# A change to a kernel

A Trainium2 kernel in raw Bass. Each change is traced through the code before it is run; then its result is given, and at the end why.

## The inputs

From the reference program:

~~~python
kernel_name = 'mk_seq_preln_d1_jaxref_r8_daf3a8'
~~~

The reference program's inputs, by name, type and shape:

~~~text
L0_attn_x: float32 [1, 2048, 256]
L0_attn_global_tokens: float32 [1, 16, 256]
L0_attn_ln_scale: float32 [256]
L0_attn_ln_bias: float32 [256]
L0_attn_Wq: float32 [256, 256]
L0_attn_Wk: float32 [256, 256]
L0_attn_Wv: float32 [256, 256]
L0_attn_Wo: float32 [256, 256]
L0_ffn_gate_w: float32 [64, 256]
L0_ffn_w_gate: float32 [64, 176, 256]
L0_ffn_w_up: float32 [64, 176, 256]
L0_ffn_w_down: float32 [64, 256, 176]
L0_ffn_sh_gate: float32 [352, 256]
L0_ffn_sh_up: float32 [352, 256]
L0_ffn_sh_down: float32 [256, 352]
~~~

## The kernel

This version passes the check below. Parts that the changes do not touch are left out, as marked.

~~~python
from contextlib import ExitStack
import concourse.bass as bass
from concourse import mybir
F32 = mybir.dt.float32
BF16 = mybir.dt.bfloat16
I32 = mybir.dt.int32
U32 = mybir.dt.uint32
ALU = mybir.AluOpType
ACT = mybir.ActivationFunctionType
AX = mybir.AxisListType
P = 128
T, D = 2048, 256
NT = T // P
DC = D // P
H, HD, G, WIN = 16, 16, 16, 32
BLK = 64
NB = P // BLK
WK = WIN + BLK
NK = WK + G
RG = 4
NJ = H // RG
HV = HD + 1
EX, TOPK, F, FS = 64, 6, 176, 352
CAP = 2 * ((T * TOPK + EX - 1) // EX)
MAIN = 256
TPE = CAP // P
FT = F - P
W1C = 2 * P + 64 + FT
META = D
ROW = 272
ZW = 2176
LN_EPS = 1e-5
SM_SCALE = float(HD) ** -0.5
NEG = -1e30
BIG = 1 << 15
UN = 4
SG = 512
class Step:
    def __init__(self, off, i=None, coef=0):
        self.off, self.i, self.coef = off, i, coef
    def __add__(self, n):
        return Step(self.off + n, self.i, self.coef)
    def __sub__(self, n):
        return self + -n
    def times(self, per, n=0):
        const = per * self.off + n
        return const if self.i is None else self.i * (per * self.coef) + const
    def turn(self, per, n=0, ring=UN):
        const = per * (self.off // ring) + n
        return const if self.i is None else self.i * (per * self.coef // ring) + const
    @property
    def slot(self):
        return self.off % UN
    @property
    def odd(self):
        return self.off % 2
    def first(self, n=1):
        return self.i is None and self.off < n
def build(nc, x, glob, ln_s, ln_b, wq, wk, wv, wo, gate, w1, w2, shg, shu, shd, out):
    rows = nc.dram_tensor("expert_rows", (EX * CAP, ROW), F32, kind="Internal").ap()
    acc_a = nc.dram_tensor("acc_a", (T + CAP, D), F32, kind="Internal").ap()
    acc_b = nc.dram_tensor("acc_b", (T + CAP, D), F32, kind="Internal").ap()
    with ExitStack() as ctx:
        def sb(name, shape, dt=F32):
            return ctx.enter_context(nc.sbuf_tensor(name, shape, dt))
        def sem(name):
            return ctx.enter_context(nc.semaphore(name))
        def sem2(name, n=2):
            return [sem(f"{name}{j}") for j in range(n)]
        PS = ctx.enter_context(nc.psum_tensor("PS", [P, 8, 512], F32))
        passed = sem("passed")
        def hold(e, sm, value):
            e.wait_ge(sm, value)
            if not isinstance(value, int):
                e.sem_inc(passed, 1)
        ident = sb("ident", [P, P])
        tri = sb("tri", [P, P], BF16)
        ones = sb("ones", [P, P], BF16)
        mask = sb("mask", [P, 2, NB, NK])
        parity = sb("parity", [P, 2])
        iota_e = sb("iota_e", [P, EX])
        token1 = sb("token1", [P, NT])
        spare1 = sb("spare1", [P, TPE])
        lns = sb("lns", [P, 2, DC])
        gT = sb("gT", [P, DC, G])
        wq_s, wk_s, wv_s, wo_s = (sb(n, [P, DC, D]) for n in ("wq_s", "wk_s", "wv_s", "wo_s"))
        gate_s = sb("gate_s", [P, DC, EX])
        shg_s = sb("shg_s", [P, DC, FS])
        shu_s = sb("shu_s", [P, DC, FS])
        shd_s = sb("shd_s", [P, 3, D])
        XA = sb("XA", [P, NT, D])
        XN = sb("XN", [P, 2, D])
# ... lines 93 to 106 left out
        QT = sb("QT", [P, 2, DC, NB, 2, BLK])
        KW = sb("KW", [P, 2, DC, NB, NK])
        VS = sb("VS", [P, 2, H, HV])
        VW = sb("VW", [P, 2, NB, H, HV])
        SM = sb("SM", [P, 2, H, NK])
        smax = sb("smax", [P, H])
        PT = sb("PT", [P, 2, NJ, P])
        rden = sb("rden", [P, H])
        AO = sb("AO", [P, 2, D])
        AOT = sb("AOT", [P, 2, DC, P])
        X1 = sb("X1", [P, NT, D])
        XR = sb("XR", [P, 2, ROW])
        X2T = sb("X2T", [P, 2, DC, P])
        X2all = sb("X2all", [P, DC, T])
        gmax = sb("gmax", [P, 1])
        gexp = sb("gexp", [P, EX])
        gsum = sb("gsum", [P, 1])
        ginv = sb("ginv", [P, 1])
# ... lines 125 to 129 left out
        hotp = sb("hotp", [P, TOPK, EX])
        M = sb("M", [P, EX], BF16)
        Macc = sb("Macc", [P, EX], BF16)
        place = sb("place", [P, EX])
        over = sb("over", [P, TOPK])
        slotf = sb("slotf", [P, 2, TOPK])
        slot = sb("slot", [P, 2, TOPK], I32)
        cmaxf = sb("cmaxf", [P, 1])
        cmax = sb("cmax", [P, 1], I32)
        SS = sb("SS", [P, 2, SG])
        SH = sb("SH", [P, 3, SG])
        W1 = sb("W1", [P, UN, DC, W1C])
        W2 = sb("W2", [P, UN, 2, D])
        XG = sb("XG", [P, UN, 2, ROW])
        XET = sb("XET", [P, 2, DC, MAIN])
        hit = sb("hit", [P, 2, TOPK])
        wsel = sb("wsel", [P, UN, 2])
        lost = sb("lost", [P, 2])
        dest = sb("dest", [P, UN, 2], I32)
        SL = sb("SL", [P, 2, 2, MAIN])
        HE = sb("HE", [P, 2, 2, MAIN])
        YE = sb("YE", [P, UN, 2, D])
        zero = sb("zero", [P, ZW])
        w_loaded = sem("w_loaded")
        sh_loaded = sem("sh_loaded")
        init_done = sem("init_done")
        dconst = sem("dconst")
        zero_ready, rows_zeroed = sem("zero_ready"), sem2("rows_zeroed", TPE)
        glob_done, glob_evac = sem("glob_done"), sem("glob_evac")
        x_loaded = sem2("x_loaded", 4)
        dve_0 = sem("dve_0")
        dve_b, dve_c, dve_d = sem("dve_b"), sem("dve_c"), sem("dve_d")
        pool_d = sem("pool_d")
        norm_ready = sem("norm_ready")
# ... lines 164 to 173 left out
        aot_done, aot_evac = sem("aot_done"), sem("aot_evac")
        wo_done, x1_ready, x2_ready = sem("wo_done"), sem("x1_ready"), sem("x2_ready")
        x2t_evac = sem("x2t_evac")
        gate_done, gmax_ready, gexp_ready = sem("gate_done"), sem("gmax_ready"), sem("gexp_ready")
        row_ready = sem("row_ready")
        m_ready, pos_done, pos_evac = sem("m_ready"), sem("pos_done"), sem("pos_evac")
        slot_ready, slot_stored = sem("slot_ready"), sem2("slot_stored")
        cnt_done, cmax_ready = sem("cnt_done"), sem("cmax_ready")
        routed = sem("routed")
        sh_done, sh_silu, sh_mul = sem("sh_done"), sem("sh_silu"), sem("sh_mul")
        shd_done, sh_add = sem("shd_done"), sem("sh_add")
        a_ready, b_ready = sem("a_ready"), sem("b_ready")
        ew_loaded = sem2("ew_loaded", UN)
        idx_ready = sem("idx_ready")
# ... lines 188 to 199 left out
        AOT_ps = PS[:, 4, 0:D].rearrange("p (c q) -> p c q", c=DC)
        X2T_ps = PS[:, 4, D:2 * D].rearrange("p (c q) -> p c q", c=DC)
        XT_ps = PS[:, 5, 0:D].rearrange("p (c q) -> p c q", c=DC)
        V_ps = PS[:, 5, D:2 * D]
        O_ps = PS[:, 5, 0:H * HV].rearrange("p (h v) -> p h v", h=H)
        WO_ps = PS[:, 6, 0:D]
        gate_ps = PS[:, 6, D:D + EX]
        pos_ps = PS[:, 6, D + EX:D + 2 * EX]
        cnt_ps = PS[:, 6, D + 2 * EX:D + 3 * EX]
        Q_ps = PS[:, 7, 0:D].rearrange("p (c q) -> p c q", c=DC)
        K_ps = PS[:, 7, D:2 * D].rearrange("p (c q) -> p c q", c=DC)
        def steps(engine, step):
            for j in range(PEEL):
                step(Step(j))
            with engine.Fori(0, (NT - PEEL) // 2) as i:
                step(Step(PEEL, i, 2))
                step(Step(PEEL + 1, i, 2))
            for j in range(3):
                step(Step(NT + j))
        def in_flight(engine, step):
            for j in range(UN):
                step(Step(j))
            with engine.Fori(0, EX // UN - 2) as i:
                for j in range(UN):
                    step(Step(UN + j, i, UN))
            for j in range(UN):
                step(Step(EX - UN + j))
        def has(e):
            return e.i is not None or 0 <= e.off < EX
        def has_a(s):
            return s.i is not None or s.off < NT
        def has_b(s):
            return s.i is not None or 1 <= s.off <= NT
        def has_c(s):
            return s.i is not None or 2 <= s.off <= NT + 1
        def has_d(s):
            return s.i is not None or s.off >= 3
        TAIL = (4, 7)
        NP = 11
        NW = 8
        PEEL = 6
        NBS, NC, ND, NE = 3, 12, 11, 3
        ctx.enter_context(nc.allow_low_precision(reason="whole numbers up to 16"))
        block = ctx.enter_context(nc.Block())
        @block.sync
        def _(sp):
            for q in range(4):
                n = NT // 4
                sp.dma_start(X1[:, q * n:(q + 1) * n, :], x[q * n * P:(q + 1) * n * P, :].rearrange("(t p) d -> p t d", p=P))\
                  .then_inc(x_loaded[q], 16)
            chunk = "(c p) n -> p c n"
            sp.dma_start(lns[:, 0, :], ln_s).then_inc(w_loaded, 16)
# ... lines 252 to 254 left out
            sp.dma_start(shg_s[:, :, :], shg.rearrange(chunk, p=P)).then_inc(sh_loaded, 16)
            def weights(e, j):
                sp.dma_start(W1[:, j], w1[bass.ds(e, 1)].rearrange("e p c n -> p (e c) n")).then_inc(ew_loaded[j], 16)
                sp.dma_start(W2[:, j, 0, :], w2[bass.ds(e, 1), 0:P].rearrange("e p n -> p (e n)")).then_inc(ew_loaded[j], 16)
                sp.dma_start(W2[0:FT, j, 1, :], w2[bass.ds(e, 1), P:F].rearrange("e p n -> p (e n)")).then_inc(ew_loaded[j], 16)
            slots = rows.rearrange("(e t p) r -> e p t r", t=TPE, p=P)
            def expert_rows(e, j, first, nt):
                sp.dma_start(XG[:, j, 0:nt, :], slots[bass.ds(e, 1), :, first:first + nt, :].rearrange("e p t r -> p (e t) r"))\
                  .then_inc(xg_loaded[j], 16)
            sp.wait_ge(dconst, 1)
            for j in range(UN):
                weights(j, j)
            def step(s):
                if has_a(s):
                    hold(sp, v_evac, s.times(1, 1))
                    if not s.first(2):
                        hold(sp, pv_done, s.times(RG, -RG))
                    sp.dma_start(VW[WIN:WK, s.odd, 0], VS[0:BLK, s.odd]).then_inc(vw_loaded[s.odd], 16)
                    sp.dma_start(VW[0:WK, s.odd, 1], VS[BLK - WIN:P, s.odd]).then_inc(vw_loaded[s.odd], 16)
                    if not s.first():
                        sp.dma_start(VW[0:WIN, s.odd, 0], VS[P - WIN:P, 1 - s.odd]).then_inc(vw_loaded[s.odd], 16)
            steps(sp, step)
            n0 = MAIN // P
            sp.wait_ge(routed, 1)
            for j in range(UN):
                expert_rows(j, j, 0, n0)
            for g in range(T // SG):
                n = SG // P
# ... lines 283 to 310 left out
        def _(pe):
            pe.wait_ge(w_loaded, 16 * NW)
            pe.wait_ge(init_done, 1)
            for c in range(DC):
                for d in range(DC):
# ... lines 316 to 321 left out
            def scores(b):
                pe.wait_ge(qk_evac, b.times(1, 1))
                if not b.first():
                    pe.wait_ge(pt_evac, b.times(RG))
                for half in range(2):
                    for c in range(DC):
                        for k in range(NB):
                            for g in (2 * half, 2 * half + 1):
                                r = slice(32 * g, 32 * g + 32)
                                mm = pe.matmul(S_ps[:, g, NB * c + k, :],
                                               QT[r, b.odd, c, k].rearrange("p e q -> p (e q)"),
                                               KW[r, b.odd, c, k, :], start=True, stop=True)
                    mm.then_inc(s_done, 1)
            def step(s):
                a, b, c, d = s, s - 1, s - 2, s - 3
                if has_b(s):
                    scores(b)
                if has_c(s):
                    pe.wait_ge(ao_ready, c.times(1, 1))
                    for k in range(DC):
                        mm = pe.transpose(AOT_ps[:, k, :], AO[:, c.odd, k * P:(k + 1) * P], ident[:, :])
                if has_d(s):
                    pe.wait_ge(x2_ready, d.times(1, 1))
                    for k in range(DC):
                        mm = pe.transpose(X2T_ps[:, k, :], XR[:, d.odd, k * P:(k + 1) * P], ident[:, :])
                if has_c(s) or has_d(s):
                    mm.then_inc(aot_done, 1)
                if has_a(s):
                    pe.wait_ge(xn_ready, a.times(1, 1))
                    if s.first():
                        pe.wait_ge(glob_evac, 1)
                    if not s.first():
                        pe.wait_ge(v_evac, a.times(1))
                    for k in range(DC):
                        mm = pe.transpose(XT_ps[:, k, :], XN[:, a.odd, k * P:(k + 1) * P], ident[:, :])
                    mm.then_inc(xt_done, 1)
                if has_c(s):
                    pe.wait_ge(aot_evac, c.times(1, 1))
                    if not c.first(2):
                        pe.wait_ge(slot_ready, c.times(1, -1))
                    for k in range(DC):
                        mm = pe.matmul(WO_ps, AOT[:, c.odd, k, :], wo_s[:, k, :], start=(k == 0), stop=(k == DC - 1))
                    mm.then_inc(wo_done, 1)
                if has_a(s):
                    pe.wait_ge(xt_evac, a.times(1, 1))
                    if not s.first():
# ... lines 368 to 373 left out
                    mm.then_inc(qk_done, 1)
                    for m in range(DC):
                        mm = pe.matmul(V_ps, xnT[:, a.odd, m, :], wv_s[:, m, :], start=(m == 0), stop=(m == DC - 1))
                    mm.then_inc(v_done, 1)
                if has_d(s):
                    pe.wait_ge(x2t_evac, d.times(1, 1))
                    if has_c(s):
                        pe.wait_ge(x1_ready, c.times(1, 1))
                    else:
                        pe.wait_ge(slot_ready, d.times(1))
                    for k in range(DC):
                        mm = pe.matmul(gate_ps, X2T[:, d.odd, k, :], gate_s[:, k, :], start=(k == 0), stop=(k == DC - 1))
                    mm.then_inc(gate_done, 1)
                if has_b(s):
                    def transposes(n):
                        pe.wait_ge(exp_ready, b.times(RG, 1 + n))
                        for k in range(NJ):
                            mm = pe.transpose(PT_ps[:, n, k, :], SM[:, b.odd, NJ * n + k, :], ident[:, :])
                        mm.then_inc(pt_done, 1)
                    def values(n):
                        pe.wait_ge(pt_evac, b.times(RG, n + 1))
                        if n == 0:
                            lo = 48 * (b.off // 2) + 48 - (0 if b.odd else 16)
                            pe.wait_ge(vw_loaded[b.odd], lo if b.i is None else b.i * 48 + lo)
                            pe.wait_ge(v_evac, min(b.off + 2, NT) if b.i is None else b.times(1, 2))
                        for k in range(DC):
                            for e in range(2):
# ... lines 401 to 410 left out
                if has_d(s):
                    pe.wait_ge(m_ready, d.times(1, 1))
                    pe.wait_ge(gexp_ready, d.times(1, 1))
                    pe.matmul(pos_ps, tri[:, :], M[:, :], start=True, stop=False)
                    pe.matmul(pos_ps, ones[:, :], Macc[:, :], start=False, stop=True).then_inc(pos_done, 1)
            steps(pe, step)
            pe.wait_ge(slot_ready, NT)
            pe.matmul(cnt_ps, ones[:, :], Macc[:, :], start=True, stop=True).then_inc(cnt_done, 1)
            pe.wait_ge(sh_loaded, 16 * 4)
            def shared(g):
                for f in range(3):
                    fw = min(P, FS - f * P)
                    n = 3 * 1
                    if g.first() and f < 2:
                        pass
                    else:
                        pe.wait_ge(sh_mul, g.times(3, f - 1))
                    par = f % 2
                    for u, w in enumerate((shg_s, shu_s)):
                        for d in range(DC):
                            mm = pe.matmul(PS[0:fw, 2 * par + u, :], w[:, d, f * P:f * P + fw],
                                           X2all[:, d, bass.ds(g.times(SG), SG)], start=(d == 0), stop=(d == DC - 1))
                    mm.then_inc(sh_done, 1)
                pe.wait_ge(sh_mul, g.times(3, 3))
                for t in range(SG // P):
                    if not (g.first() and t < 2):
                        pe.wait_ge(sh_add, g.times(SG // P, t - 1))
                    for f in range(3):
                        fw = min(P, FS - f * P)
                        mm = pe.matmul(PS[:, 4 + t % 2, 0:D], SH[0:fw, f, t * P:(t + 1) * P], shd_s[0:fw, f, :],
                                       start=(f == 0), stop=(f == 2))
                    mm.then_inc(shd_done, 1)
# ... lines 443 to 447 left out
            most = pe.value_load(cmax[0:1, 0:1], min_val=0, max_val=T)
            def experts(base, nt):
                n = nt * P
                def rows_t(e):
                    pe.wait_ge(xg_loaded[e.slot], e.turn(16, 16 + base * 16 // UN))
                    if base or not e.first(2):
                        pe.wait_ge(et_evac, e.times(1, base - 1))
                    for t in range(nt):
                        for d in range(DC):
                            mm = pe.transpose(PS[:, e.odd, d * MAIN + t * P:d * MAIN + (t + 1) * P],
                                              XG[:, e.slot, t, d * P:(d + 1) * P], ident[:, :])
                    mm.then_inc(et_done, 1)
                def hidden(e):
                    j, q = e.slot, e.odd
                    pe.wait_ge(ew_loaded[j], e.turn(48, 48 + base * 48 // UN))
                    pe.wait_ge(et_evac, e.times(1, base + 1))
                    if base or not e.first(2):
# ... lines 465 to 474 left out
                def down(e):
# ... lines 476 to 484 left out
                    mm.then_inc(dn_done, 1)
                def step(e):
                    if has(e + 1):
                        hidden(e + 1)
                    if has(e + 2):
                        rows_t(e + 2)
                    down(e)
# ... lines 492 to 501 left out
        @block.scalar
        def _(act):
            act.dma_start(shu_s[:, :, :], shu.rearrange("(c p) n -> p c n", p=P)).then_inc(sh_loaded, 16)
            act.dma_start(shd_s[:, 0:2, :], shd[0:2 * P, :].rearrange("(c p) n -> p c n", p=P)).then_inc(sh_loaded, 16)
            act.dma_start(shd_s[0:FS - 2 * P, 2, :], shd[2 * P:FS, :]).then_inc(sh_loaded, 16)
            act.wait_ge(zero_ready, 1)
            for q in range(4):
                act.wait_ge(x_loaded[q], 16)
            halves = rows.rearrange("(e t h r) w -> t h e (r w)", t=TPE, h=2, r=P // 2)
            for t in range(TPE):
                for h in range(2):
                    act.dma_start(halves[t, h].rearrange("e (n w) -> e n w", w=ZW),
                                  zero[h * EX:(h + 1) * EX, :].unsqueeze(1).broadcast_to([EX, P // 2 * ROW // ZW, ZW]))\
                       .then_inc(rows_zeroed[t], 16)
            na = (T + CAP) // P * D // 4
            act.dma_start(acc_a.rearrange("(p n) d -> p (n d)", p=P).rearrange("p (n w) -> p n w", w=na),
                          zero[:, 0:na].unsqueeze(1).broadcast_to([P, 4, na])).then_inc(a_ready, 16)
            act.dma_start(acc_b[T:T + CAP, :].rearrange("(p n) d -> p (n d)", p=P), zero[:, 0:CAP // P * D])\
               .then_inc(b_ready, 16)
            act.wait_ge(w_loaded, 16 * NW)
            act.wait_ge(dconst, 2)
            act.wait_ge(glob_done, 1)
            gk = PS[:, 6, 0:DC * G].rearrange("p (c g) -> p c g", c=DC)
# ... lines 525 to 529 left out
            def normalise(a):
                t = bass.ds(a.times(1), 1)
                if not a.first(2):
                    act.wait_ge(xt_done, a.times(1, -1))
                act.activation(XN[:, a.odd, :], XA[:, t, :].rearrange("p t d -> p (t d)"), ACT.Identity,
                               bias=nmean2[:, t], scale=rstd2[:, t]).then_inc(xn_ready, 1)
            def exps(b, g):
                act.wait_ge(max_ready, b.times(2, g // 2 + 1))
                for k in range(NJ):
                    h = NJ * g + k
                    i = act.activation(SM[:, b.odd, h], SM[:, b.odd, h], ACT.Exp, bias=smax[:, h:h + 1])
                i.then_inc(exp_ready, 1)
            def step(s):
                a, b, c, d = s, s - 1, s - 2, s - 3
                if has_a(s):
# ... lines 545 to 550 left out
                if has_d(s):
                    act.wait_ge(aot_done, d.times(1, 2))
                    act.copy(X2T[:, d.odd], X2T_ps)
                    act.copy(X2all[:, :, bass.ds(d.times(P), P)], X2T_ps).then_inc(x2t_evac, 1)
                if has_a(s):
                    act.wait_ge(xt_done, a.times(1, 1))
# ... lines 557 to 566 left out
                if has_a(s):
# ... lines 568 to 580 left out
                    if not s.first(2):
                        p = a - 1
                        lo = 48 * (p.off // 2) + 48 - (0 if p.odd else 16)
                        act.wait_ge(vw_loaded[p.odd], lo if p.i is None else p.i * 48 + lo)
                    act.copy(VS[:, a.odd, :, 0:HD], V_ps.rearrange("p (h v) -> p h v", h=H)).then_inc(v_evac, 1)
                def gate_exp():
                    act.wait_ge(gmax_ready, d.times(1, 1))
                    act.activation(gexp[:, :], gate_ps, ACT.Exp, bias=gmax[:, 0:1],
                                   accum_out=gsum[:, 0:1]).then_inc(gexp_ready, 1)
# ... lines 590 to 599 left out
                if has_d(s):
                    act.wait_ge(pos_done, d.times(1, 1))
                    if not d.first():
                        act.wait_ge(slot_ready, d.times(1))
                    act.copy(place[:, :], pos_ps).then_inc(pos_evac, 1)
            act.wait_ge(norm_ready, 1)
            steps(act, step)
            def shared(g):
                for f in range(3):
                    fw = min(P, FS - f * P)
                    act.wait_ge(sh_done, g.times(3, f + 1))
                    if not (g.first() and f < 2):
                        act.wait_ge(sh_mul, g.times(3, f - 1))
                    act.activation(SS[0:fw, f % 2, :], PS[0:fw, 2 * (f % 2), :], ACT.Silu).then_inc(sh_silu, 1)
# ... lines 614 to 636 left out
                def step(e):
                    if has(e + 1):
                        silus(e + 1)
                    weighted(e)
# ... lines 641 to 649 left out
        def _(dve):
# ... lines 651 to 664 left out
                def __init__(self, sem, s, per, base=0):
                    self.sem, self.s, self.per, self.n, self.base = sem, s, per, 0, base
# ... lines 667 to 674 left out
                def end(self):
                    assert self.n == self.per, (self.n, self.per)
# ... lines 677 to 688 left out
            for t in range(NT):
                if t % (NT // 4) == 0:
                    dve.wait_ge(x_loaded[t // (NT // 4)], 16)
                dve.bn_stats(stats[:, t, :], X1[:, t, :]).then_inc(stat1, 1)
            dve.wait_ge(stat1, NT)
# ... lines 694 to 708 left out
            dve.scalar_tensor_tensor(out=nmean2[:, :], in0=mv2[:, :, 0], scalar=-1.0, in1=rstd2[:, :],
                                     op0=ALU.mult, op1=ALU.mult).then_inc(norm_ready, 1)
            def layernorm(link, dst, src):
                link(dve.bn_stats(stats3[:, :], src), held=True)
                link(dve.bn_aggr(mv3[:, :], stats3[:, :]))
                v, y, t, b = nv[:, 0:1], ny[:, 0:1], nt_[:, 0:1], ni[:, 0:1]
                link(dve.tensor_scalar(v, mv3[:, 1:2], LN_EPS, None, ALU.add))
                link(dve.tensor_scalar(b, v.bitcast(I32), 1, None, ALU.logical_shift_right))
                link(dve.tensor_scalar(y.bitcast(I32), b, -1.0, float(0x5F3759DF), ALU.mult, ALU.add))
                link(dve.tensor_scalar(v, v, -0.5, None, ALU.mult))
                for k in range(3):
                    link(dve.scalar_tensor_tensor(out=t, in0=y, scalar=v, in1=y, op0=ALU.mult, op1=ALU.mult))
                    link(dve.scalar_tensor_tensor(out=rstd3[:, :] if k == 2 else y, in0=t, scalar=1.5, in1=y,
                                                  op0=ALU.add, op1=ALU.mult))
                return dve.tensor_scalar(dst, src, mv3[:, 0:1], rstd3[:, 0:1], ALU.subtract, ALU.mult)
            def split(v):
                return v.rearrange("p (c k) n -> p c k n", c=DC)
            def softmax_half(link, b, k):
                mk = mask[:, 0 if b.first() else 1]
                dve.wait_ge(s_done, b.times(2, k + 1))
                if k == 0 and not b.first(2):
                    dve.wait_ge(pt_done, b.times(RG, -RG))
                for gg in range(2):
                    i = dve.scalar_tensor_tensor(out=split(SM_v[:, b.odd, 2 * k + gg]), in0=split(S_ps[:, 2 * k + gg]),
                                                 scalar=SM_SCALE, in1=mk.unsqueeze(1).broadcast_to([P, DC, NB, NK]),
                                                 op0=ALU.mult, op1=ALU.add)
                    if gg:
                        i.then_inc(s_read, 1)
                    else:
                        link(i)
                dve.wait_ge(s_read, b.times(2, k + 1))
                if k == 0 and not b.first():
                    dve.wait_ge(exp_ready, b.times(RG))
                h = slice(8 * k, 8 * k + 8)
                dve.tensor_reduce(smax[:, h], SM[:, b.odd, h, :], AX.X, ALU.max, negate=True).then_inc(max_ready, 1)
            def signal(ins, sm, s):
                ins.then_inc(sm, 1)
                dve.wait_ge(sm, s.times(1, 1))
            def step(s):
                b, c, d = s - 1, s - 2, s - 3
                lb = Chain(dve_b, b, NBS)
                lc = Chain(dve_c, c, NC)
                ld = Chain(dve_d, d, ND)
                if has_b(s):
                    softmax_half(lb, b, 0)
                    softmax_half(lb, b, 1)
                if has_c(s):
                    xr = XR[:, c.odd, :]
                    dve.wait_ge(wo_done, c.times(1, 1))
                    dve.wait_ge(res_ready, 4)
                    x1 = X1[:, bass.ds(c.times(1), 1), :].rearrange("p t d -> p (t d)")
                    dve.tensor_tensor(x1, WO_ps, x1, ALU.add).then_inc(x1_ready, 1)
                    hold(dve, x1_ready, c.times(1, 1))
                    if not c.first(2):
                        hold(dve, slot_stored[c.odd], c.turn(96, ring=2))
                    signal(layernorm(lc, xr[:, 0:D], x1), x2_ready, c)
                    lc.end()
                if has_d(s):
                    xr = XR[:, d.odd, :]
                    dve.wait_ge(gate_done, d.times(1, 1))
                    signal(dve.tensor_reduce(gmax[:, :], gate_ps, AX.X, ALU.max, negate=True), gmax_ready, d)
                    dve.wait_ge(gexp_ready, d.times(1, 1))
                    ld(dve.reciprocal(ginv[:, :], gsum[:, :]))
                    ld(dve.tensor_scalar(gexp[:, :], gexp[:, :], ginv[:, 0:1], None, ALU.mult), held=True)
                    ld(dve.max(top[:, :], gexp[:, :]), held=True)
                    ld(dve.max_index(topi[:, :], top[:, :], gexp[:, :]))
                    idx, wts = (xr[:, META + k * TOPK:META + (k + 1) * TOPK] for k in range(2))
                    ld(dve.tensor_copy(idx, topi[:, 0:TOPK]))
                    if not d.first():
                        dve.wait_ge(slot_ready, d.times(1))
                    ld(dve.tensor_scalar(slotf[:, d.odd, :], idx, float(CAP), -float(BIG * (CAP - 1)), ALU.mult, ALU.add))
                    ld(dve.tensor_tensor(hot[:, :, :], iota_e[:, :].unsqueeze(1).broadcast_to([P, TOPK, EX]),
                                         idx.unsqueeze(2).broadcast_to([P, TOPK, EX]), ALU.is_equal))
                    signal(dve.tensor_reduce(M[:, :], hot[:, :, :].rearrange("p k e -> p e k"), AX.X, ALU.add),
                           m_ready, d)
                    ld(dve.tensor_reduce(wsum[:, :], top[:, 0:TOPK], AX.X, ALU.add))
                    ld(dve.tensor_scalar(wsum[:, :], wsum[:, :], 1e-20, None, ALU.add))
                    ld(dve.reciprocal(winv[:, :], wsum[:, :]))
                    ld(dve.tensor_scalar(wts, top[:, 0:TOPK], winv[:, 0:1], None, ALU.mult))
                    signal(dve.tensor_copy(xr[:, META + 2 * TOPK:META + 2 * TOPK + 1], token1[:, bass.ds(d.times(1), 1)]),
                           row_ready, d)
                if has_b(s):
                    dve.wait_ge(pv_done, b.times(RG, RG))
                    if not b.first(2):
                        dve.wait_ge(aot_done, b.times(1, -1))
                    lb(dve.reciprocal(rden[:, :], O_ps[:, :, HD]))
                    signal(dve.tensor_tensor(AO[:, b.odd, :].rearrange("p (h v) -> p h v", h=H), O_ps[:, :, 0:HD],
                                             rden[:, :].unsqueeze(2).broadcast_to([P, H, HD]), ALU.mult), ao_ready, b)
                    lb.end()
                if has_d(s):
                    ld.end()
            steps(dve, step)
            dve.wait_ge(cnt_done, 1)
            dve.tensor_reduce(cmaxf[:, :], cnt_ps, AX.X, ALU.max).then_inc(dconst, 1)
            dve.wait_ge(dconst, 3)
            dve.tensor_copy(cmax[:, :], cmaxf[:, :]).then_inc(cmax_ready, 1)
            def shared(g):
                for f in range(3):
                    fw = min(P, FS - f * P)
                    dve.wait_ge(sh_silu, g.times(3, f + 1))
                    if not g.first() and f == 0:
                        dve.wait_ge(shd_done, g.times(SG // P))
                    dve.tensor_tensor(SH[0:fw, f, :], SS[0:fw, f % 2, :], PS[0:fw, 2 * (f % 2) + 1, :],
                                      ALU.mult).then_inc(sh_mul, 1)
                for t in range(SG // P):
                    dve.wait_ge(shd_done, g.times(SG // P, t + 1))
                    x1 = X1[:, bass.ds(g.times(SG // P, t), 1), :].rearrange("p t d -> p (t d)")
                    dve.tensor_tensor(x1, PS[:, 4 + t % 2, 0:D], x1, ALU.add).then_inc(sh_add, 1)
            shared(Step(0))
            with dve.Fori(0, T // SG - 1) as i:
# ... lines 819 to 821 left out
            def experts(base, nt, first):
                n = nt * P
                def choices(e):
                    j = e.slot
                    link = Chain(dve_e, e, NE, base * NE)
                    dve.wait_ge(xg_loaded[j], e.turn(16, 16 + base // UN * 16))
                    if base or not e.first(UN):
                        dve.wait_ge(y_stored[j], e.turn(16 * nt, base // UN * 32))
                    idx, wts = (XG[:, j, 0:nt, META + k * TOPK:META + (k + 1) * TOPK] for k in range(2))
                    token = XG[:, j, 0:nt, META + 2 * TOPK]
                    hh = hit[:, 0:nt, :]
                    link(dve.scalar_tensor_tensor(out=hh, in0=idx, scalar=iota_e[:, bass.ds(e.times(1), 1)], in1=wts,
                                                  op0=ALU.is_equal, op1=ALU.mult))
                    link(dve.tensor_reduce(wsel[:, j, 0:nt], hh, AX.X, ALU.add))
                    link(dve.scalar_tensor_tensor(out=lost[:, 0:nt], in0=token, scalar=0.0, in1=spare1[:, first:first + nt],
                                                  op0=ALU.is_equal, op1=ALU.mult))
                    dve.scalar_tensor_tensor(out=dest[:, j, 0:nt], in0=lost[:, 0:nt], scalar=-1.0, in1=token,
                                             op0=ALU.add, op1=ALU.add).then_inc(idx_ready, 1)
                    link.end()
                def rows_t(e):
                    dve.wait_ge(et_done, e.times(1, base + 1))
                    if base or not e.first(2):
                        dve.wait_ge(gt_done, e.times(1, base - 1))
                    dve.tensor_copy(XET[:, e.odd, :, 0:n],
                                    PS[:, e.odd, :].rearrange("p (c n) -> p c n", c=DC)[:, :, 0:n]).then_inc(et_evac, 1)
                def products(e):
# ... lines 848 to 854 left out
                    dve.tensor_tensor(HE[0:FT, q, 1, 0:n], SL[0:FT, q, 1, 0:n], PS[64:64 + FT, TAIL[q], 0:n], ALU.mult)\
                       .then_inc(h_ready, 1)
                def step(e):
                    if has(e + 1):
                        products(e + 1)
                    if has(e + 2):
                        rows_t(e + 2)
                    if has(e + 1):
                        choices(e + 1)
# ... lines 864 to 875 left out
        def _(pool):
            count = [0]
            def link(ins):
                count[0] += 1
                ins.then_inc(cst, 1)
                pool.wait_ge(cst, count[0])
# ... lines 882 to 893 left out
                                                pattern=[[1, WK]], channel_multiplier=-1))
                        link(pool.affine_select(out=mk, in_=mk, compare_op=ALU.is_ge, fill=NEG, base=WIN,
                                                pattern=[[-1, WK]], channel_multiplier=1))
            link(pool.memset(mask[:, 0, 0, 0:WIN], NEG))
            link(pool.iota(iota_e[:, :], pattern=[[1, EX]], base=0, channel_multiplier=0,
                           allow_small_or_imprecise_dtypes=True))
            link(pool.iota(token1[:, :], pattern=[[P, NT]], base=1, channel_multiplier=1,
                           allow_small_or_imprecise_dtypes=True))
            pool.iota(spare1[:, :], pattern=[[P, TPE]], base=T + 1, channel_multiplier=1,
                      allow_small_or_imprecise_dtypes=True).then_inc(init_done, 1)
            for q in range(4):
                n = NT // 4
                pool.wait_ge(xa_ready, n * (q + 1))
                pool.tensor_tensor(X1[:, q * n:(q + 1) * n, :], X1[:, q * n:(q + 1) * n, :], XA[:, q * n:(q + 1) * n, :],
                                   ALU.add).then_inc(res_ready, 1)
            class PoolChain:
                def __init__(self, d):
                    self.d, self.n = d, 0
                def __call__(self, ins):
                    self.n += 1
                    ins.then_inc(pool_d, 1)
                    hold(pool, pool_d, self.d.times(NP, self.n))
            def step(s):
                if has_d(s):
                    d = s - 3
                    hold(pool, pos_evac, d.times(1, 1))
                    lp = PoolChain(d)
                    lp(pool.tensor_tensor(hotp[:, :, :], hot[:, :, :],
                                          place[:, :].unsqueeze(1).broadcast_to([P, TOPK, EX]), ALU.mult))
                    lp(pool.tensor_tensor(Macc[:, :], Macc[:, :], M[:, :], ALU.add))
                    w = EX // 2
                    while w:
                        lp(pool.tensor_tensor(hotp[:, :, 0:w], hotp[:, :, 0:w], hotp[:, :, w:2 * w], ALU.add))
                        w //= 2
                    pos = hotp[:, :, 0]
                    lp(pool.tensor_scalar(over[:, :], pos, float(BIG), float(BIG * (CAP - 1)), ALU.mult, ALU.max))
                    lp(pool.tensor_tensor(over[:, :], over[:, :], pos, ALU.add))
                    lp(pool.tensor_tensor(over[:, :], over[:, :], slotf[:, d.odd, :], ALU.add))
                    if not d.first(2):
                        hold(pool, slot_stored[d.odd], d.turn(96, ring=2))
                    pool.tensor_copy(slot[:, d.odd, :], over[:, :]).then_inc(slot_ready, 1)
                    hold(pool, slot_ready, d.times(1, 1))
                    assert lp.n == NP
                    if d.first(TPE):
                        pool.wait_ge(rows_zeroed[d.off], 32)
                    hold(pool, row_ready, d.times(1, 1))
                    for k in range(TOPK):
                        pool.indirect_dma_start(rows, bass.IndirectOffsetOnAxis(ap=slot[:, d.odd, k:k + 1], axis=0),
                                                XR[:, d.odd, :], None, bounds_check=EX * CAP - 1,
                                                oob_is_err=False).then_inc(slot_stored[d.odd], 16)
            steps(pool, step)
            for t in range(2):
                pool.wait_ge(slot_stored[t], 96 * NT // 2)
            pool.sem_inc(routed, 1)
            pool.wait_ge(cmax_ready, 1)
            most = pool.value_load(cmax[0:1, 0:1], min_val=0, max_val=T)
            def added(e, target, nt, base):
                for t in range(nt):
                    pool.indirect_dma_start(target, bass.IndirectOffsetOnAxis(ap=dest[:, e.slot, t:t + 1], axis=0),
                                            YE[:, e.slot, t, :], None, bounds_check=T + CAP - 1, oob_is_err=True,
                                            compute_op=ALU.add).then_inc(y_stored[e.slot], 16)
            def main(e):
                hold(pool, y_ready, e.times(1, 1))
# ... lines 957 to 962 left out
            def rest(e):
                hold(pool, y_ready, e.times(1, EX + 1))
                hold(pool, idx_ready, e.times(1, EX + 1))
                if not e.first():
                    before = e - 1
                    hold(pool, y_stored[before.slot], before.turn(16 * n1, 16 * n1 + 16 * n0 * EX // UN))
                added(e, acc_a, n1, EX)
# ... lines 970 to 983 left out
            pool.dma_start(out.rearrange("(q r) d -> q (r d)", r=8), acc_a[0:T, :].rearrange("(q r) d -> q (r d)", r=8),
                           accum_op=ALU.add, max_dma_last_dim=8192).then_inc(out_summed, 16)
            pool.wait_ge(out_summed, 16)
def kernel(**inputs):
# ... lines 988 to 1010 left out
    for name, v in data:
        v = _np.ascontiguousarray(v)
        arrays[f"in_{name}"] = v
        args.append(nc.dram_tensor(f"in_{name}", v.shape, _mybir.dt.from_np(v.dtype), kind="ExternalInput").ap())
    args.append(nc.dram_tensor("out", (T, D), F32, kind="ExternalOutput").ap())
# ... lines 1016 to 1019 left out
~~~

## The check

Each version is built for the chip and then run in the instruction-level simulator with its race detector on. The run must end, and the outputs must be finite and agree with the reference within bounds. A version can fail by a data race, a semaphore race, a deadlock, NaN or inf, wrong values, a read of memory that it has not written, or a refusal by the build. The simulator fills memory that was never written with NaN and refuses most reads of bytes that still belong to an earlier tile.

## Change 1, to the kernel above

~~~diff
--- before.py
+++ after.py
@@ -28,7 +28,7 @@
 W1C = 2 * P + 64 + FT
 META = D
 ROW = 272
-ZW = 2176
+ZW = 1216
 LN_EPS = 1e-5
 SM_SCALE = float(HD) ** -0.5
 NEG = -1e30
@@ -79,8 +79,11 @@
         mask = sb("mask", [P, 2, NB, NK])
         parity = sb("parity", [P, 2])
         iota_e = sb("iota_e", [P, EX])
-        token1 = sb("token1", [P, NT])
-        spare1 = sb("spare1", [P, TPE])
+        token_id = sb("token_id", [P, NT], I32)
+        spare = sb("spare", [P, TPE], I32)
+        place_in = sb("place_in", [P, TPE])
+        filled = sb("filled", [P, EX, TPE], I32)
+        unfilled = sb("unfilled", [P, EX, TPE], I32)
         lns = sb("lns", [P, 2, DC])
         gT = sb("gT", [P, DC, G])
         wq_s, wk_s, wv_s, wo_s = (sb(n, [P, DC, D]) for n in ("wq_s", "wk_s", "wv_s", "wo_s"))
@@ -115,7 +118,7 @@
         AO = sb("AO", [P, 2, D])
         AOT = sb("AOT", [P, 2, DC, P])
         X1 = sb("X1", [P, NT, D])
-        XR = sb("XR", [P, 2, ROW])
+        XR = sb("XR", [P, UN, ROW])
         X2T = sb("X2T", [P, 2, DC, P])
         X2all = sb("X2all", [P, DC, T])
         gmax = sb("gmax", [P, 1])
@@ -133,7 +136,7 @@
         place = sb("place", [P, EX])
         over = sb("over", [P, TOPK])
         slotf = sb("slotf", [P, 2, TOPK])
-        slot = sb("slot", [P, 2, TOPK], I32)
+        slot = sb("slot", [P, UN, TOPK], I32)
         cmaxf = sb("cmaxf", [P, 1])
         cmax = sb("cmax", [P, 1], I32)
         SS = sb("SS", [P, 2, SG])
@@ -144,7 +147,7 @@
         XET = sb("XET", [P, 2, DC, MAIN])
         hit = sb("hit", [P, 2, TOPK])
         wsel = sb("wsel", [P, UN, 2])
-        lost = sb("lost", [P, 2])
+        kept = sb("kept", [P, 2], I32)
         dest = sb("dest", [P, UN, 2], I32)
         SL = sb("SL", [P, 2, 2, MAIN])
         HE = sb("HE", [P, 2, 2, MAIN])
@@ -154,7 +157,7 @@
         sh_loaded = sem("sh_loaded")
         init_done = sem("init_done")
         dconst = sem("dconst")
-        zero_ready, rows_zeroed = sem("zero_ready"), sem2("rows_zeroed", TPE)
+        zero_ready = sem("zero_ready")
         glob_done, glob_evac = sem("glob_done"), sem("glob_evac")
         x_loaded = sem2("x_loaded", 4)
         dve_0 = sem("dve_0")
@@ -177,7 +180,7 @@
         gate_done, gmax_ready, gexp_ready = sem("gate_done"), sem("gmax_ready"), sem("gexp_ready")
         row_ready = sem("row_ready")
         m_ready, pos_done, pos_evac = sem("m_ready"), sem("pos_done"), sem("pos_evac")
-        slot_ready, slot_stored = sem("slot_ready"), sem2("slot_stored")
+        slot_ready, slot_stored = sem("slot_ready"), sem2("slot_stored", UN)
         cnt_done, cmax_ready = sem("cnt_done"), sem("cmax_ready")
         routed = sem("routed")
         sh_done, sh_silu, sh_mul = sem("sh_done"), sem("sh_silu"), sem("sh_mul")
@@ -203,19 +206,14 @@
         V_ps = PS[:, 5, D:2 * D]
         O_ps = PS[:, 5, 0:H * HV].rearrange("p (h v) -> p h v", h=H)
         WO_ps = PS[:, 6, 0:D]
-        gate_ps = PS[:, 6, D:D + EX]
-        pos_ps = PS[:, 6, D + EX:D + 2 * EX]
-        cnt_ps = PS[:, 6, D + 2 * EX:D + 3 * EX]
+        gate_ps = PS[:, 4, 0:EX]
+        pos_ps = PS[:, 4, EX:2 * EX]
+        cnt_ps = PS[:, 4, 2 * EX:3 * EX]
         Q_ps = PS[:, 7, 0:D].rearrange("p (c q) -> p c q", c=DC)
         K_ps = PS[:, 7, D:2 * D].rearrange("p (c q) -> p c q", c=DC)
         def steps(engine, step):
-            for j in range(PEEL):
+            for j in range(NT + 3):
                 step(Step(j))
-            with engine.Fori(0, (NT - PEEL) // 2) as i:
-                step(Step(PEEL, i, 2))
-                step(Step(PEEL + 1, i, 2))
-            for j in range(3):
-                step(Step(NT + j))
         def in_flight(engine, step):
             for j in range(UN):
                 step(Step(j))
@@ -237,7 +235,6 @@
         TAIL = (4, 7)
         NP = 11
         NW = 8
-        PEEL = 6
         NBS, NC, ND, NE = 3, 12, 11, 3
         ctx.enter_context(nc.allow_low_precision(reason="whole numbers up to 16"))
         block = ctx.enter_context(nc.Block())
@@ -336,6 +333,8 @@
                 a, b, c, d = s, s - 1, s - 2, s - 3
                 if has_b(s):
                     scores(b)
+                if s.i is not None or s.off >= 4:
+                    pe.wait_ge(pos_evac, d.times(1))
                 if has_c(s):
                     pe.wait_ge(ao_ready, c.times(1, 1))
                     for k in range(DC):
@@ -343,7 +342,7 @@
                 if has_d(s):
                     pe.wait_ge(x2_ready, d.times(1, 1))
                     for k in range(DC):
-                        mm = pe.transpose(X2T_ps[:, k, :], XR[:, d.odd, k * P:(k + 1) * P], ident[:, :])
+                        mm = pe.transpose(X2T_ps[:, k, :], XR[:, d.slot, k * P:(k + 1) * P], ident[:, :])
                 if has_c(s) or has_d(s):
                     mm.then_inc(aot_done, 1)
                 if has_a(s):
@@ -357,8 +356,8 @@
                     mm.then_inc(xt_done, 1)
                 if has_c(s):
                     pe.wait_ge(aot_evac, c.times(1, 1))
-                    if not c.first(2):
-                        pe.wait_ge(slot_ready, c.times(1, -1))
+                    if not c.first():
+                        pe.wait_ge(x1_ready, c.times(1))
                     for k in range(DC):
                         mm = pe.matmul(WO_ps, AOT[:, c.odd, k, :], wo_s[:, k, :], start=(k == 0), stop=(k == DC - 1))
                     mm.then_inc(wo_done, 1)
@@ -377,10 +376,6 @@
                     mm.then_inc(v_done, 1)
                 if has_d(s):
                     pe.wait_ge(x2t_evac, d.times(1, 1))
-                    if has_c(s):
-                        pe.wait_ge(x1_ready, c.times(1, 1))
-                    else:
-                        pe.wait_ge(slot_ready, d.times(1))
                     for k in range(DC):
                         mm = pe.matmul(gate_ps, X2T[:, d.odd, k, :], gate_s[:, k, :], start=(k == 0), stop=(k == DC - 1))
                     mm.then_inc(gate_done, 1)
@@ -505,14 +500,6 @@
             act.dma_start(shd_s[:, 0:2, :], shd[0:2 * P, :].rearrange("(c p) n -> p c n", p=P)).then_inc(sh_loaded, 16)
             act.dma_start(shd_s[0:FS - 2 * P, 2, :], shd[2 * P:FS, :]).then_inc(sh_loaded, 16)
             act.wait_ge(zero_ready, 1)
-            for q in range(4):
-                act.wait_ge(x_loaded[q], 16)
-            halves = rows.rearrange("(e t h r) w -> t h e (r w)", t=TPE, h=2, r=P // 2)
-            for t in range(TPE):
-                for h in range(2):
-                    act.dma_start(halves[t, h].rearrange("e (n w) -> e n w", w=ZW),
-                                  zero[h * EX:(h + 1) * EX, :].unsqueeze(1).broadcast_to([EX, P // 2 * ROW // ZW, ZW]))\
-                       .then_inc(rows_zeroed[t], 16)
             na = (T + CAP) // P * D // 4
             act.dma_start(acc_a.rearrange("(p n) d -> p (n d)", p=P).rearrange("p (n w) -> p n w", w=na),
                           zero[:, 0:na].unsqueeze(1).broadcast_to([P, 4, na])).then_inc(a_ready, 16)
@@ -753,18 +740,18 @@
                     softmax_half(lb, b, 0)
                     softmax_half(lb, b, 1)
                 if has_c(s):
-                    xr = XR[:, c.odd, :]
+                    xr = XR[:, c.slot, :]
                     dve.wait_ge(wo_done, c.times(1, 1))
                     dve.wait_ge(res_ready, 4)
                     x1 = X1[:, bass.ds(c.times(1), 1), :].rearrange("p t d -> p (t d)")
                     dve.tensor_tensor(x1, WO_ps, x1, ALU.add).then_inc(x1_ready, 1)
                     hold(dve, x1_ready, c.times(1, 1))
-                    if not c.first(2):
-                        hold(dve, slot_stored[c.odd], c.turn(96, ring=2))
+                    if not c.first(UN):
+                        hold(dve, slot_stored[c.slot], c.turn(96))
                     signal(layernorm(lc, xr[:, 0:D], x1), x2_ready, c)
                     lc.end()
                 if has_d(s):
-                    xr = XR[:, d.odd, :]
+                    xr = XR[:, d.slot, :]
                     dve.wait_ge(gate_done, d.times(1, 1))
                     signal(dve.tensor_reduce(gmax[:, :], gate_ps, AX.X, ALU.max, negate=True), gmax_ready, d)
                     dve.wait_ge(gexp_ready, d.times(1, 1))
@@ -785,8 +772,8 @@
                     ld(dve.tensor_scalar(wsum[:, :], wsum[:, :], 1e-20, None, ALU.add))
                     ld(dve.reciprocal(winv[:, :], wsum[:, :]))
                     ld(dve.tensor_scalar(wts, top[:, 0:TOPK], winv[:, 0:1], None, ALU.mult))
-                    signal(dve.tensor_copy(xr[:, META + 2 * TOPK:META + 2 * TOPK + 1], token1[:, bass.ds(d.times(1), 1)]),
-                           row_ready, d)
+                    signal(dve.tensor_copy(xr[:, META + 2 * TOPK:META + 2 * TOPK + 1].bitcast(I32),
+                                           token_id[:, bass.ds(d.times(1), 1)]), row_ready, d)
                 if has_b(s):
                     dve.wait_ge(pv_done, b.times(RG, RG))
                     if not b.first(2):
@@ -801,6 +788,15 @@
             dve.wait_ge(cnt_done, 1)
             dve.tensor_reduce(cmaxf[:, :], cnt_ps, AX.X, ALU.max).then_inc(dconst, 1)
             dve.wait_ge(dconst, 3)
+            dve.tensor_tensor(filled[:, :, :], place_in[:, :].unsqueeze(1).broadcast_to([P, EX, TPE]),
+                              cnt_ps.unsqueeze(2).broadcast_to([P, EX, TPE]), ALU.is_lt).then_inc(dconst, 1)
+            dve.wait_ge(dconst, 4)
+            dve.tensor_scalar(unfilled[:, :, :], filled[:, :, :], 1, None, ALU.bitwise_xor).then_inc(dconst, 1)
+            dve.tensor_scalar(filled[:, :, :], filled[:, :, :], -1.0, None, ALU.mult).then_inc(dconst, 1)
+            dve.wait_ge(dconst, 6)
+            dve.tensor_tensor(unfilled[:, :, :], unfilled[:, :, :], spare[:, :].unsqueeze(1).broadcast_to([P, EX, TPE]),
+                              ALU.mult).then_inc(dconst, 1)
+            dve.wait_ge(dconst, 7)
             dve.tensor_copy(cmax[:, :], cmaxf[:, :]).then_inc(cmax_ready, 1)
             def shared(g):
                 for f in range(3):
@@ -828,15 +824,17 @@
                     if base or not e.first(UN):
                         dve.wait_ge(y_stored[j], e.turn(16 * nt, base // UN * 32))
                     idx, wts = (XG[:, j, 0:nt, META + k * TOPK:META + (k + 1) * TOPK] for k in range(2))
-                    token = XG[:, j, 0:nt, META + 2 * TOPK]
+                    token = XG[:, j, 0:nt, META + 2 * TOPK].bitcast(I32)
+                    mine = (bass.ds(e.times(1), 1), slice(first, first + nt))
                     hh = hit[:, 0:nt, :]
                     link(dve.scalar_tensor_tensor(out=hh, in0=idx, scalar=iota_e[:, bass.ds(e.times(1), 1)], in1=wts,
                                                   op0=ALU.is_equal, op1=ALU.mult))
                     link(dve.tensor_reduce(wsel[:, j, 0:nt], hh, AX.X, ALU.add))
-                    link(dve.scalar_tensor_tensor(out=lost[:, 0:nt], in0=token, scalar=0.0, in1=spare1[:, first:first + nt],
-                                                  op0=ALU.is_equal, op1=ALU.mult))
-                    dve.scalar_tensor_tensor(out=dest[:, j, 0:nt], in0=lost[:, 0:nt], scalar=-1.0, in1=token,
-                                             op0=ALU.add, op1=ALU.add).then_inc(idx_ready, 1)
+                    link(dve.tensor_tensor(kept[:, 0:nt], token, filled[:, mine[0], mine[1]].rearrange("p e t -> p (e t)"),
+                                           ALU.bitwise_and))
+                    dve.tensor_tensor(dest[:, j, 0:nt], kept[:, 0:nt],
+                                      unfilled[:, mine[0], mine[1]].rearrange("p e t -> p (e t)"),
+                                      ALU.bitwise_or).then_inc(idx_ready, 1)
                     link.end()
                 def rows_t(e):
                     dve.wait_ge(et_done, e.times(1, base + 1))
@@ -897,10 +895,10 @@
             link(pool.memset(mask[:, 0, 0, 0:WIN], NEG))
             link(pool.iota(iota_e[:, :], pattern=[[1, EX]], base=0, channel_multiplier=0,
                            allow_small_or_imprecise_dtypes=True))
-            link(pool.iota(token1[:, :], pattern=[[P, NT]], base=1, channel_multiplier=1,
+            link(pool.iota(token_id[:, :], pattern=[[P, NT]], base=0, channel_multiplier=1))
+            link(pool.iota(place_in[:, :], pattern=[[P, TPE]], base=0, channel_multiplier=1,
                            allow_small_or_imprecise_dtypes=True))
-            pool.iota(spare1[:, :], pattern=[[P, TPE]], base=T + 1, channel_multiplier=1,
-                      allow_small_or_imprecise_dtypes=True).then_inc(init_done, 1)
+            pool.iota(spare[:, :], pattern=[[P, TPE]], base=T, channel_multiplier=1).then_inc(init_done, 1)
             for q in range(4):
                 n = NT // 4
                 pool.wait_ge(xa_ready, n * (q + 1))
@@ -929,21 +927,19 @@
                     lp(pool.tensor_scalar(over[:, :], pos, float(BIG), float(BIG * (CAP - 1)), ALU.mult, ALU.max))
                     lp(pool.tensor_tensor(over[:, :], over[:, :], pos, ALU.add))
                     lp(pool.tensor_tensor(over[:, :], over[:, :], slotf[:, d.odd, :], ALU.add))
-                    if not d.first(2):
-                        hold(pool, slot_stored[d.odd], d.turn(96, ring=2))
-                    pool.tensor_copy(slot[:, d.odd, :], over[:, :]).then_inc(slot_ready, 1)
+                    if not d.first(UN):
+                        hold(pool, slot_stored[d.slot], d.turn(96))
+                    pool.tensor_copy(slot[:, d.slot, :], over[:, :]).then_inc(slot_ready, 1)
                     hold(pool, slot_ready, d.times(1, 1))
                     assert lp.n == NP
-                    if d.first(TPE):
-                        pool.wait_ge(rows_zeroed[d.off], 32)
                     hold(pool, row_ready, d.times(1, 1))
                     for k in range(TOPK):
-                        pool.indirect_dma_start(rows, bass.IndirectOffsetOnAxis(ap=slot[:, d.odd, k:k + 1], axis=0),
-                                                XR[:, d.odd, :], None, bounds_check=EX * CAP - 1,
-                                                oob_is_err=False).then_inc(slot_stored[d.odd], 16)
+                        pool.indirect_dma_start(rows, bass.IndirectOffsetOnAxis(ap=slot[:, d.slot, k:k + 1], axis=0),
+                                                XR[:, d.slot, :], None, bounds_check=EX * CAP - 1,
+                                                oob_is_err=False).then_inc(slot_stored[d.slot], 16)
             steps(pool, step)
-            for t in range(2):
-                pool.wait_ge(slot_stored[t], 96 * NT // 2)
+            for t in range(UN):
+                pool.wait_ge(slot_stored[t], 96 * NT // UN)
             pool.sem_inc(routed, 1)
             pool.wait_ge(cmax_ready, 1)
             most = pool.value_load(cmax[0:1, 0:1], min_val=0, max_val=T)
~~~

### Trace

1. Hunks in order.
- `ZW` goes from 2176 to 1216, so `zero` shrinks.
- `token1`, `spare1` become `token_id`, `spare` (I32). `place_in`, `filled`, `unfilled` are new.
- `XR`, `slot` and `slot_stored` go from 2 to UN=4 deep. `lost` becomes `kept` (I32). `rows_zeroed` goes.
- `gate_ps`, `pos_ps`, `cnt_ps` move from bank 6 to bank 4, columns 0..191, on top of `AOT_ps` (columns 0..255).
- `steps` is fully unrolled; `PEEL` goes.
- PE: new wait on `pos_evac`; the WO wait becomes `x1_ready`; two waits before the gate matmul go.
- ACT: the `x_loaded` waits and six zeroing DMAs of `rows` go.
- DVE: ring indices change, the token is copied as I32, four mask instructions run after `cnt_done`, and `choices` uses bit operations.
- Pool: iotas and the slot ring change; the `rows_zeroed` wait goes.

2. Sizes. CAP = 2*192 = 384 and TPE = 3. `na` = 2432//128*256//4 = 1216, equal to the new ZW, and `acc_b` needs `CAP // P * D` = 768 columns. Both reads fit `zero`. Bytes per partition: `filled` and `unfilled` add 1536, `XR` 2176, `slot` 48, `place_in` 12; `zero` gives back 3840. Use falls.

3. Unrolled loop. Every `Step` now has `i` None, so `times` and `turn` give plain integers and `hold` never increments `passed`. Does the integer branch of the `vw_loaded` target hold past the old peel? For p=2, 48+48-16 = 80, and the even semaphore has 32+48 = 80. For p=3, 96 against 48+48. For p=14, 48*7+32 = 368, and 32+7*48 = 368. `min(b.off + 2, NT)` caps the last at 16. All reachable.

4. Ring of four. Each use of a slot adds 6*16 = 96. `hold(dve, slot_stored[c.slot], c.turn(96))` at c=4 asks 96, met by d=0; at c=15 it asks 288 on slot 3, met by d=3, 7, 11. The Pool waits the same way. The final wait is 96*16//4 = 384 for four uses. PE reads `XR[:, d.slot]`, DVE writes metadata to `d.slot`, and the DMA reads `d.slot`: indices agree. Columns 269..271 of a row travel in the DMA too; who fills them is in left-out lines.

5. Bank 4 hazards. Can an AOT transpose overwrite a live gate or pos? At s=4, d=1, `pe.wait_ge(pos_evac, d.times(1))` asks 1, so tile 0's pos is copied. The gate was read before that: pos waits `gexp_ready`, which follows `gmax_ready`. At s=18 the wait is 15. At s=3 nothing preceded. The transposes therefore enter a bank no engine is reading.

6. Can the gate matmul hit AOT still being evacuated? PE has already waited `aot_evac` c+1 in the same step before WO, and `x2t_evac` d+1 just before the gate. At s=18 there is no c and no new AOT. The Trainium skill says accesses by two engines to one bank and quadrant collide even at disjoint columns; here ACT's X2T and AOT reads are complete before DVE's `gmax` read, and `gmax_ready` precedes ACT's exponential. The pos matmul waits `gexp_ready` d+1. A `start=True` clears the bank's bits, but no other accumulation group in bank 4 is open then.

7. Bank 6 keeps WO and the early `gk`. `pe.wait_ge(x1_ready, c.times(1))` at c=1 asks 1, so DVE has read tile 0's WO. The dropped waits before the gate guarded bank 6, which the gate has left.

8. Deadlock? At step s PE waits for `pos_evac` of d-1, which ACT does at the end of step s-1 after `pos_done` and `slot_ready` of d-2. Beyond its own chain, Pool waits only for pos, `row_ready` and stores of d-4. DVE signals `m_ready` and `row_ready` before its `pv_done` wait. No edge leads back to PE's step s.

9. The count after the loop. `cnt_ps` sits in bank 4, and `shared` writes `PS[:, 4 + t % 2, 0:D]`. Could PE overwrite the count before the new `filled` reads it? PE waits `sh_mul` 3 first; DVE issues those products after `dve.wait_ge(dconst, 4)`, which `filled` satisfies on completion. Closed. The cnt matmul waits `slot_ready` 16, which implies pos 15 was evacuated and `Macc` is final.

10. `dconst`: earlier waits use 1 and 2; cmaxf makes 3, `filled` 4, xor and negate 5 and 6, the spare product 7. The waits at 3, 4, 6, 7 match. The xor reads `filled` and the negate overwrites it with no wait between: a write after read on one engine. The skill describes VectorE as FIFO, with the next operation starting after the pipe empties; its stale-read warning concerns reads after writes. On that account the later write likely touches elements the xor has consumed; how the detector judges the pair is open.

11. Values. `place_in` = 128t+p matches the `(e t p)` row order. A row is filled when place < count, giving -1; otherwise 0. `unfilled` is 0 or 2048+128t+p, at most 2431, exact in fp32 and below T+CAP. `token & -1 | 0` is the token id; `x & 0 | spare` is a spare row whatever x held. The skill states bitwise operations pass raw bits. `filled` has one PSUM input, which is legal. `place_in` and `spare` are written before or at `init_done`, on which PE waits before any work that leads to `cnt_done`.

12. Unzeroed `rows`. Unfilled rows of `expert_rows` now hold NaN, and `expert_rows(j, j, 0, n0)` loads 256 rows per expert against an average near 192. Does NaN reach a token? `hit` gives 0*NaN in that partition only; `wsel` is NaN for that partition. In the hidden product the row is one moving column. In the down product, whose lines are left out, each output row should be one token row. The scatter sends it to a spare row, and `out` accumulates `acc_a[0:T]`. NaN stays outside the output.

13. Transposes of such rows are the delicate point: `pe.transpose(PS[:, e.odd, ...], XG[...], ident)`. As ordinary arithmetic, NaN times identity zeros would spread over the block. The skill describes a transpose mode of the array writing the input uncast, which moves data rather than summing it. It does not state how a NaN fares in fp32. The integer token survives because `choices` reads `XG` directly.

14. Removed `x_loaded` waits on ACT: its printed users read `XA` after `norm_ready`, and the accumulator zeroing reads `zero` only, guarded by `zero_ready`. Nothing lost its order.

15. Weighing. Synchronisation, banks, counts and indices close. The riskiest new access is the load and transpose of never-written rows of `expert_rows`; the integer mask `bitwise_and` with `filled` routes the resulting NaN to spare rows. The remaining risk is that NaN is refused on the way or spreads in the transpose. The forecast is a pass, with NaN as the likeliest failure.

Verdict before the run: it passes the check (chance of passing: 66 in 100).

### Result

The version produced NaN or inf.

~~~text
NonfiniteError: expert_rows has 12240 nan elements, 17.578125%
~~~

## Trying a fix

Steps 12 and 15 name this load. One `expert_rows(j, j, 0, n0)` reads 128*2*272 = 69632 elements; 12240 NaN are 45 rows of 272, or 17.578125%. Masking comes after the read. A repair must zero `rows` before scatters, in pieces fitting the smaller `zero`.

~~~diff
--- before.py
+++ after.py
@@ -158,5 +158,5 @@
         init_done = sem("init_done")
         dconst = sem("dconst")
-        zero_ready = sem("zero_ready")
+        zero_ready, rows_zeroed = sem("zero_ready"), sem2("rows_zeroed", TPE)
         glob_done, glob_evac = sem("glob_done"), sem("glob_evac")
         x_loaded = sem2("x_loaded", 4)
@@ -501,4 +501,11 @@
             act.dma_start(shd_s[0:FS - 2 * P, 2, :], shd[2 * P:FS, :]).then_inc(sh_loaded, 16)
             act.wait_ge(zero_ready, 1)
+            halves = rows.rearrange("(e t h r) w -> t h e (r w)", t=TPE, h=2, r=P // 2)
+            zw = 4 * ROW
+            for t in range(TPE):
+                for h in range(2):
+                    act.dma_start(halves[t, h].rearrange("e (n w) -> e n w", w=zw),
+                                  zero[h * EX:(h + 1) * EX, 0:zw].unsqueeze(1).broadcast_to([EX, P // 2 * ROW // zw, zw]))\
+                       .then_inc(rows_zeroed[t], 16)
             na = (T + CAP) // P * D // 4
             act.dma_start(acc_a.rearrange("(p n) d -> p (n d)", p=P).rearrange("p (n w) -> p n w", w=na),
@@ -933,4 +940,6 @@
                     hold(pool, slot_ready, d.times(1, 1))
                     assert lp.n == NP
+                    if d.first(TPE):
+                        pool.wait_ge(rows_zeroed[d.off], 32)
                     hold(pool, row_ready, d.times(1, 1))
                     for k in range(TOPK):
~~~

Six DMAs write every row, each taking an expert's 64 rows in 16 pieces of 1088 columns, inside the 1216 of `zero`. Tile d reaches only row groups up to d, so waits of 32 order zeroing before the scatters, and `routed` orders it before the loads. Three semaphores return, likely within the total. The integer masks and the in-place negate after the xor now run past the old stop and may hide a second fault, but a pass is the likelier result. Chance of passing: 83 in 100.

The patched version passed the check.

The run confirms that zeroed rows cure the unwritten read; the patched version was not run on a chip. It gives up the change's saving of six zeroing DMAs and their Pool waits, but keeps the smaller `zero`, the integer masks, the four-deep ring and the bank move. The `x_loaded` waits stay out. The first cause's "must zero `rows`" is too strong: a load that covers only filled rows would avoid the read too. No hunk was tested alone.

## Why change 1 failed

The deciding rule is the stated check: memory never written holds NaN, and a version fails by reading it. The masks `filled` and `unfilled` choose only a destination, after the load.

Before the change, six ACT transfers filled `rows`, and `pool.wait_ge(rows_zeroed[d.off], 32)` put them before the scatters that could reach the same rows. The first kernel also needed the zeros as data, since its token test compared with 0.0.

Harm on a chip is unclear (not run). The masks send empty rows to spare rows, but old DRAM bytes may be NaN, and a transpose that summed products would spread one.

The trace in hindsight. Step 12 reached the place and then asked the wrong question: it tested only "Does NaN reach a token?". The load itself was enough to fail. The printed code showed this: `slots[bass.ds(e, 1), :, first:first + nt, :]` has no bound by count, and no remaining printed line writes the empty rows. Step 15 named the refusal as a risk but ranked it below a pass.

Step 13 leaned on the transpose mode moving data. The Trainium skill's page on TensorE calls it a MATMUL with identity as the other operand, which is no ground for taking a NaN as contained.

Step 10 cited each operation waiting for the pipe to empty, though the skill says one that is not held starts earlier. That wording was too strong, but it does not bear on this result. Step 3's "Every `Step` now has `i` None" holds only for the loop in `steps`: `in_flight` keeps its `Fori`, so `hold` can still increment `passed` there. That does not bear on the result either. The sizes, ring counts and bank 4 order recount correctly, and the patched version passes with them.

To carry over. When a change removes the initialisation of a sparsely scattered DRAM buffer and masks the results instead, check whether any load still covers the unwritten rows: under this check the load itself fails, before the mask can act.
